# A change to a kernel

A Trainium2 kernel in Tile for eight cores. Each change is traced through the code before it is run; then its result is given, and at the end why.

## The inputs

From the reference program:

~~~python
kernel_name = 'mk_prb_d1_jaxref_r4_d49618'
~~~

The reference program's inputs, by name, type and shape, before any split over the cores:

~~~text
L0_attn_x: bfloat16 [8, 1024, 256]
L0_attn_W_in: bfloat16 [256, 512]
L0_attn_b_in: bfloat16 [512]
L0_attn_conv_w: bfloat16 [256, 1, 4]
L0_attn_conv_b: bfloat16 [256]
L0_attn_W_bc: bfloat16 [256, 32]
L0_attn_b_bc: bfloat16 [32]
L0_attn_W_dt: bfloat16 [256, 256]
L0_attn_b_dt: bfloat16 [256]
L0_attn_A_log: bfloat16 [256, 16]
L0_attn_D: bfloat16 [256]
L0_attn_W_out: bfloat16 [256, 256]
L0_attn_b_out: bfloat16 [256]
L0_attn_ln_g: bfloat16 [256]
L0_attn_ln_b: bfloat16 [256]
L0_ffn_gate_w: bfloat16 [256, 8]
L0_ffn_w1: bfloat16 [8, 256, 512]
L0_ffn_b1: bfloat16 [8, 512]
L0_ffn_ln1_g: bfloat16 [8, 512]
L0_ffn_ln1_b: bfloat16 [8, 512]
L0_ffn_w2: bfloat16 [8, 512, 256]
L0_ffn_b2: bfloat16 [8, 256]
L0_ffn_ln_g: bfloat16 [256]
L0_ffn_ln_b: bfloat16 [256]
~~~

## The kernel

This version passes the check below. Parts that the changes do not touch are left out, as marked.

~~~python
from concourse import bass, mybir
from concourse.masks import make_identity
BF = mybir.dt.bfloat16
F32 = mybir.dt.float32
I32 = mybir.dt.int32
U32 = mybir.dt.uint32
ALU = mybir.AluOpType
ACT = mybir.ActivationFunctionType
AX = mybir.AxisListType
ENG = mybir.EngineType
EPS = 1e-5
NT = 8
NS = 23
BATCHES = [list(range(0, 6)), list(range(6, 12)), list(range(12, 18)), list(range(18, 23))]
# ... lines 15 to 20 left out
def kernel(tc, ins, outs):
    nc = tc.nc
    V, S, G, T = nc.vector, nc.scalar, nc.gpsimd, nc.tensor
    dma = nc.sync.dma_start
    i_ = lambda n: ins["L0_" + n]
    with (
        tc.sbuf_pool(name="const", bufs=1) as cp,
        tc.sbuf_pool(name="work", bufs=1) as wp,
        tc.psum_pool(name="psum", bufs=1) as pp,
        tc.tile_pool(name="dram", bufs=1, space=bass.MemoryType.DRAM) as dp,
        tc.manual_schedule(engines={ENG.Activation, ENG.PE, ENG.DVE, ENG.Pool}),
    ):
        def pm(shape, dt, name):
            return pp.tile(shape, dt, name=name, bufs=4, tag="m")
        ident = cp.tile([128, 128], BF, name="ident")
        make_identity(nc, ident[:])
        eps_c = cp.tile([128, 1], F32, name="eps_c")
        V.memset(eps_c[:], EPS)
        ones = cp.tile([128, 128], BF, name="ones")
        V.memset(ones[:], 1.0)
        x_sb = cp.tile([128, NT, 256], BF, name="x_sb", tag="x_sb")
        xv = i_("attn_x")[0].rearrange("(k p) d -> p k d", p=128)
        w_in = cp.tile([128, 2, 512], BF, name="w_in")
        dma(out=x_sb[:, 0:2, :], in_=xv[:, 0:2, :])
        dma(out=x_sb[:, 2:4, :], in_=xv[:, 2:4, :])
# ... lines 46 to 75 stand in the diff
        ys_d = dp.tile([NS * 128, 256], BF, name="ys_d")
        dma(out=xs_d[:, :].rearrange("(j p) d -> p j d", p=128), in_=zt[:].unsqueeze(1).to_broadcast([128, NS, 256]))
        b1e = cp.tile([8, 512], BF, name="b1e")
# ... lines 79 to 86 stand in the diff
        V.memset(b_outr[:], 0.0)
        cwf = cp.tile([128, 2, 4], F32, name="cwf")
        G.tensor_copy(cwf[:], cw[:])
        dconv = cp.tile([128, 2, 4, 128], BF, name="dconv")
        for h in range(2):
            for j in range(4):
                G.tensor_scalar(dconv[:, h, j, :], ident[:], cwf[:, h, j:j + 1], None, op0=ALU.mult)
        cvf = cp.tile([128, 10], F32, name="cvf")
        G.tensor_copy(cvf[:], cv[:])
# ... lines 96 to 101 stand in the diff
        V.memset(mhalf[:], -0.5)
        mv = cp.tile([128, NT, 2], F32, name="mv")
# ... lines 104 to 113 stand in the diff
            V.reciprocal(rstd0[:, c * 4:c * 4 + 4], rstd0[:, c * 4:c * 4 + 4])
            for k in range(c * 4, c * 4 + 4):
                V.tensor_scalar(xn[:, k, :], x_sb[:, k, :], mv[:, k, 0:1], rstd0[:, k:k + 1], op0=ALU.subtract, op1=ALU.mult)
        def x_trans(c, kp, act):
            pt = pm([128, 2, 2, 128], BF, "pt")
            for kk in range(2):
                k = c * 4 + kp * 2 + kk
                for h in range(2):
                    T.transpose(pt[:, h, kk, :], xn[:, k, h * 128:(h + 1) * 128], ident[:])
            k0 = c * 4 + kp * 2
            o, p = xnT[:, :, k0 * 128:(k0 + 2) * 128], pt[:].rearrange("p h k t -> p h (k t)")
            S.activation(o, p, ACT.Identity) if act else V.tensor_copy(o, p)
# ... lines 126 to 130 left out
        uT = cp.tile([128, NT, 256], BF, name="uT")
        btok = cp.tile([128, NT, 16], F32, name="btok")
        cT = cp.tile([16, 1024], BF, name="cT")
        c_d = dp.tile([16, 1024], BF, name="c_d")
        cbc = {}
        def in_proj(c, o):
            p = pm([128, 512], F32, "pin")
            for k in range(2):
                T.matmul(p[:], w_in[:, k, o * 128:(o + 1) * 128], xnT[:, k, CS[c]], start=k == 0, stop=k == 1)
            return p
        def ssm_in(c, h, act):
            p = in_proj(c, h)
            o = xs[:, h, 3 + c * 512:3 + (c + 1) * 512]
            if act:
                S.activation(o, p[:], ACT.Identity, bias=b_in[:, h:h + 1])
            else:
                V.tensor_scalar(o, p[:], b_in[:, h:h + 1], None, op0=ALU.add)
        def conv(c, h):
            p = pm([128, 512], F32, "pcv")
            for j in range(4):
                T.matmul(p[:], dconv[:, h, j, :], xs[:, h, c * 512 + j:c * 512 + j + 512], start=j == 0, stop=j == 3)
            S.activation(xc[:, h, CS[c]], p[:], ACT.Silu, bias=conv_b[:, h:h + 1])
        def gate_in(c, o):
            p = in_proj(c, 2 + o)
            S.activation(gate[:, o, CS[c]], p[:], ACT.Silu, bias=b_in[:, 2 + o:3 + o])
        def c_proj(c, act):
            sl = CS[c]
            p = pm([128, 512], F32, "pct")
            for k in range(2):
                T.matmul(p[:16, :], w_bc[:, k, 16:32], xc[:, k, sl], start=k == 0, stop=k == 1)
            if act:
                S.activation(cT[:, sl], p[:16, :], ACT.Identity, bias=b_bccf[:, 0:1])
            else:
                V.tensor_scalar(cT[:, sl], p[:16, :], b_bccf[:, 0:1], None, op0=ALU.add)
            dma(out=c_d[:, sl], in_=cT[:, sl])
        def c_bcast(c, q):
            t = wp.tile([128, 4, 512], BF, name="cbc", bufs=4)
            dma(out=t[:], in_=c_d[q * 4:q * 4 + 4, CS[c]].partition_broadcast(128))
            cbc[c, q] = t
        def b_proj(c):
            pb = pm([128, 4, 16], F32, "pb")
            for k in range(4):
                tk = slice(c * 512 + k * 128, c * 512 + (k + 1) * 128)
                for kk in range(2):
                    T.matmul(pb[:, k, :], xc[:, kk, tk], w_bc[:, kk, 0:16], start=kk == 0, stop=False)
                T.matmul(pb[:, k, :], ones[:], b_bcr[:, 0:16], start=False, stop=True)
            V.tensor_copy(btok[:, c * 4:c * 4 + 4, :], pb[:])
        def dt_proj(c, h):
            sl = CS[c]
            p = pm([128, 512], F32, "pdt")
            for k in range(2):
                T.matmul(p[:], w_dt[:, k, h * 128:(h + 1) * 128], xc[:, k, sl], start=k == 0, stop=k == 1)
            S.activation(dt[:, h, sl], p[:], ACT.Softplus, bias=b_dt[:, h:h + 1])
        def u_mul(c, h):
            V.tensor_tensor(u[:, h, CS[c]], dt[:, h, CS[c]], xc[:, h, CS[c]], op=ALU.mult)
        def u_trans(c, kp, act):
            pt = pm([128, 2, 2, 128], BF, "ptu")
            for h in range(2):
                for kk in range(2):
                    k = c * 4 + kp * 2 + kk
                    T.transpose(pt[:, kk, h, :], u[:, h, k * 128:(k + 1) * 128], ident[:])
# ... lines 192 to 262 stand in the diff
            for e2 in e2s:
                V.memset(e2[:], 0.0)
                V.memset(e2[:, 0:1], 1.0)
        w_out = cp.tile([128, 2, 256], BF, name="w_out")
        def bcast(name, n):
            t = cp.tile([128, n], BF, name="bc_" + name)
            dma(out=t[:], in_=i_(name)[:].partition_broadcast(128))
            return t
        late = {}
        def late_loads():
            dma(out=b2e[:8, :], in_=i_("ffn_b2")[:, :])
            dma(out=brows[1:2], in_=i_("ffn_ln1_b")[:, :].unsqueeze(0))
            dma(out=w_out[:], in_=i_("attn_W_out")[:, :].rearrange("(k p) o -> p k o", p=128))
            dma(out=b_outr[0:1, :], in_=i_("attn_b_out")[:].unsqueeze(0))
            for n in ("attn_ln_g", "attn_ln_b", "ffn_ln_g", "ffn_ln_b"):
                late[n] = bcast(n, 256)
        def expert_biases():
            b1s = cp.tile([8, 2], F32, name="b1s")
            b2s = b1s
            V.tensor_reduce(b1s[:, 0:1], b1e[:], axis=AX.X, op=ALU.add)
            V.tensor_scalar(b1s[:, 0:1], b1s[:, 0:1], 1.0 / 512, None, op0=ALU.mult)
            V.tensor_scalar(b1e[:], b1e[:], b1s[:, 0:1], None, op0=ALU.subtract)
            V.tensor_reduce(b2s[:, 1:2], b2e[:8], axis=AX.X, op=ALU.add)
# ... lines 286 to 296 stand in the diff
            V.tensor_scalar(wos[:], wos[:], 1.0 / 256, None, op0=ALU.mult)
            for k in range(2):
                V.tensor_scalar(w_out[:, k, :], w_out[:, k, :], wos[:, k:k + 1], None, op0=ALU.subtract)
            bos = cp.tile([1, 1], F32, name="bos")
            V.tensor_reduce(bos[:], b_outr[0:1, :], axis=AX.X, op=ALU.add)
            V.tensor_scalar(bos[:], bos[:], 1.0 / 256, None, op0=ALU.mult)
            V.tensor_scalar(b_outr[0:1, :], b_outr[0:1, :], bos[:, 0:1], None, op0=ALU.subtract)
        xb = cp.tile([128, NT, 256], BF, name="xb")
        def residual():
            beb = cp.tile([128, 256], BF, name="beb")
            V.tensor_tensor(beb[:], late["attn_ln_b"][:], late["ffn_ln_b"][:], op=ALU.add)
            V.tensor_tensor(xb[:], x_sb[:], beb[:].unsqueeze(1).to_broadcast([128, NT, 256]), op=ALU.add)
        m8 = cp.tile([128, NT, 8], F32, name="m8")
        ix = cp.tile([128, NT, 8], U32, name="ix")
        ixf = cp.tile([128, NT, 2], F32, name="ixf")
        oh = cp.tile([128, NT * 2, 8], F32, name="oh")
        ohv = oh[:].rearrange("p (k s) e -> p k s e", s=2)
        mask = cp.tile([128, 9, 8], BF, name="mask")
        mf = mask[:].rearrange("p k e -> p (k e)")
        cum = cp.tile([128, 9, 8], F32, name="cum")
        pr = cp.tile([128, NT, 2, 8], F32, name="pr")
        pos = cp.tile([128, NT, 2], U32, name="pos")
        eti = cp.tile([1, NS], I32, name="eti")
        wts = cp.tile([128, NT, 2], F32, name="wts")
        combb = cp.tile([128, NT, 8], BF, name="combb")
        combT = cp.tile([128, NT, 128], BF, name="combT")
        def route_top():
# ... lines 324 to 329 stand in the diff
            V.tensor_tensor(oh[:], iota8[:].unsqueeze(1).to_broadcast([128, NT * 2, 8]), ixf[:].rearrange("p k s -> p (k s)").unsqueeze(2).to_broadcast([128, NT * 2, 8]), op=ALU.is_equal)
            V.tensor_tensor(mask[:, 0:8, :], ohv[:, :, 0, :], ohv[:, :, 1, :], op=ALU.add)
        def route_count():
            pc = pm([128, 9, 8], F32, "pc")
            pcf = pc[:].rearrange("p k e -> p (k e)")
            T.matmul(pcf, lst[:], mf, start=True, stop=False, skip_group_check=True)
            for s in range(1, 9):
                T.matmul(pcf[:, s * 8:72], ones[:], mf[:, 0:72 - s * 8], start=False, stop=s == 8, skip_group_check=True)
            V.tensor_copy(cum[:], pc[:])
        def route_pos():
            ti = cp.tile([128, 8], I32, name="ti")
            V.tensor_scalar(ti[:], cum[:, 8, :], 127.0, None, op0=ALU.add)
# ... lines 342 to 347 left out
            V.tensor_tensor_scan(tinc[:], one8[:], tf[:], 0.0, op0=ALU.mult, op1=ALU.add)
            base = cp.tile([128, 8], F32, name="base")
            V.tensor_tensor(base[:], tinc[:], tf[:], op=ALU.subtract)
            V.tensor_scalar(base[:], base[:], 128.0, None, op0=ALU.mult)
            V.tensor_tensor(cum[:, 0:8, :], cum[:, 0:8, :], base[:].unsqueeze(1).to_broadcast([128, 8, 8]), op=ALU.add)
            V.tensor_tensor(pr[:], ohv, cum[:, 0:8, :].unsqueeze(2).to_broadcast([128, 8, 2, 8]), op=ALU.mult)
            posf = cp.tile([128, NT, 2], F32, name="posf")
            V.tensor_reduce(posf[:], pr[:], axis=AX.X, op=ALU.add)
            V.tensor_copy(pos[:], posf[:])
            late["tinc"] = tinc
        def route_tiles():
            cmp = cp.tile([1, NS, 8], F32, name="cmp")
            V.tensor_tensor(cmp[:], late["tinc"][0:1, :].unsqueeze(1).to_broadcast([1, NS, 8]), iotas[:].unsqueeze(2).to_broadcast([1, NS, 8]), op=ALU.is_le)
            etf = cp.tile([1, NS], F32, name="etf")
            V.tensor_reduce(etf[:], cmp[:], axis=AX.X, op=ALU.add)
            V.tensor_scalar(eti[:], etf[:], 7.0, None, op0=ALU.min)
        def route_w1():
            V.tensor_tensor(wts[:, :, 1], m8[:, :, 1], m8[:, :, 0], op=ALU.subtract)
            S.activation(wts[:, :, 1], wts[:, :, 1], ACT.Exp)
        def route_w2():
            V.tensor_scalar(wts[:, :, 0], wts[:, :, 1], 1.0, None, op0=ALU.add)
            V.reciprocal(wts[:, :, 0], wts[:, :, 0])
            V.tensor_tensor(wts[:, :, 1], wts[:, :, 1], wts[:, :, 0], op=ALU.mult)
            V.tensor_tensor(pr[:], ohv, wts[:].unsqueeze(3).to_broadcast([128, NT, 2, 8]), op=ALU.mult)
            V.tensor_tensor(combb[:], pr[:, :, 0, :], pr[:, :, 1, :], op=ALU.add)
            V.memset(combT[:], 0.0)
        def route_comb():
            ptc = pm([128, NT, 128], BF, "ptc")
            for k in range(NT):
                T.transpose(ptc[:8, k, :], combb[:, k, :], ident[:])
            S.activation(combT[:8], ptc[:8], ACT.Identity)
        scat = []
        def scatter(k):
            for s in range(2):
                ii = G.indirect_dma_start(out=xs_d[:, :], out_offset=bass.IndirectOffsetOnAxis(ap=pos[:, k, s:s + 1], axis=0), in_=xn[:, k, :], in_offset=None)
                if scat:
                    tc.declare_no_dep(ii.ins, group="scat", reason="rows are distinct")
                tc.add_to_no_dep_group("scat", ii.ins)
                scat.append(ii)
# ... lines 387 to 397 stand in the diff
            if j == 0:
                state["ss", b] = wp.tile([128, 6], F32, name="ss", bufs=2)
            e = T.value_load(eti[0:1, i:i + 1], min_val=0, max_val=7)
            state["e", i] = e
            x = xg[b][:, j, :]
            pt = pm([128, 2, 128], BF, "pxt")
            for k in range(2):
                T.transpose(pt[:, k, :], x[:, k * 128:(k + 1) * 128], ident[:])
            xt = wp.tile([128, 2, 128], BF, name="xt", bufs=3)
            S.activation(xt[:], pt[:], ACT.Identity)
            state["xt", i] = xt
# ... lines 409 to 420 stand in the diff
            r = wp.tile([128, 6], F32, name="mr", bufs=2)
            G.tensor_scalar(t[:, :n], state["ss", b][:, :n], EPS, None, op0=ALU.add)
            G.tensor_tensor(r[:, :n], t[:, :n], mhalf[:, :n], op=ALU.pow)
            for j in range(n):
                G.tensor_tensor(e2s[j][:, 1:2], t[:, j:j + 1], r[:, j:j + 1], op=ALU.mult)
            state["r", b] = r
        def st_b(i):
            b, j = i // 6, i % 6
            dg = wp.tile([128, 128], BF, name="dg", bufs=2)
            V.tensor_scalar(dg[:], ident[:], state["r", b][:, j:j + 1], None, op0=ALU.mult)
            x = xg[b][:, j, :]
            px = pm([128, 3, 128], F32, "px")
            for k in range(2):
                T.matmul(px[:, k, :], x[:, k * 128:(k + 1) * 128], dg[:], start=True, stop=True)
            T.matmul(px[:, 2, :], e2s[j][:], dg[:], start=True, stop=True)
            xst = wp.tile([128, 3, 128], BF, name="xst", bufs=6)
            S.activation(xst[:], px[:], ACT.Identity)
            state["xst", i] = xst
        def st_c1(i):
            e, xst = state["e", i], state["xst", i]
            pt = pm([128, 4, 128], F32, "pmm")
# ... lines 442 to 448 stand in the diff
            state["gl", i] = gl
        def st_c2(i):
# ... lines 451 to 459 stand in the diff
            sq = wp.tile([128, 256], BF, name="sqn", bufs=2)
            ss = wp.tile([128, 1], F32, name="ssn", bufs=4)
            S.activation(sq[:], p[:], ACT.Square, scale=1.0 / 16, accum_out=ss[:])
            t = wp.tile([128, 1], F32, name="tn", bufs=4)
            r = wp.tile([128, 1], F32, name="rn", bufs=4)
            G.tensor_scalar(t[:], ss[:], EPS, None, op0=ALU.add)
            G.tensor_tensor(r[:], t[:], mhalf[:, 0:1], op=ALU.pow)
            return r
        def norm2(p, r, gb, k, out):
            o = wp.tile([128, 256], BF, name="o", bufs=2)
            V.scalar_tensor_tensor(o[:], p[:], r[:], gb[:], op0=ALU.mult, op1=ALU.mult)
            V.tensor_tensor(out[:, k, :], xb[:, k, :], o[:], op=ALU.add)
        def moe_get(k):
            yg_ = []
            for s in range(2):
                t = wp.tile([128, 256], BF, name="yge", bufs=6)
                G.indirect_dma_start(out=t[:], out_offset=None, in_=ys_d[:, :], in_offset=bass.IndirectOffsetOnAxis(ap=pos[:, k, s:s + 1], axis=0))
                yg_.append(t)
            state["yg", k] = yg_
        def moe_mm(k):
            p = pm([128, 256], F32, "pmo")
            T.matmul(p[:], combT[:, k, :], b2e[:], start=True, stop=False)
            T.matmul(p[:], ident[:], xn[:, k, :], start=False, stop=False)
            for s in range(2):
                dg = wp.tile([128, 128], BF, name="dgw", bufs=3)
                V.tensor_scalar(dg[:], ident[:], wts[:, k, s:s + 1], None, op0=ALU.mult)
                T.matmul(p[:], dg[:], state["yg", k][s][:], start=False, stop=s == 1)
            state["mo", k] = (p, norm1(p))
        def moe_fin(k, out):
            p, r = state["mo", k]
            norm2(p, r, late["ffn_ln_g"], k, out)
        def mam_mm(k):
            tk = slice(k * 128, (k + 1) * 128)
            p = pm([128, 256], F32, "pmo")
            for h in range(2):
                T.matmul(p[:], yg[:, h, tk], w_out[:, h, :], start=h == 0, stop=False)
            T.matmul(p[:], ones[:], b_outr[:], start=False, stop=False)
            T.matmul(p[:], ident[:], xn[:, k, :], start=False, stop=True)
            state["ma", k] = (p, norm1(p))
        def mam_fin(k, out):
            p, r = state["ma", k]
            norm2(p, r, late["attn_ln_g"], k, out)
# ... lines 502 to 506 left out
        def at(j, f, *a):
            plan.setdefault(j, []).append((f, a))
        def do_exp(j):
            c, h, n = steps[j]
            dA = wp.tile([128, 512], BF, name="dA", bufs=LOOK + 2)
            S.activation(dA[:], dt[:, h, CS[c]], ACT.Exp, scale=aneg[:, h, n:n + 1])
            dAs[j] = dA
        def do_bd(c, n):
            t = wp.tile([128, 4, 128], BF, name="bdiag", bufs=5)
            G.affine_select(out=t[:], in_=btok[:, c * 4:c * 4 + 4, n:n + 1].to_broadcast([128, 4, 128]), compare_op=ALU.is_equal, fill=0.0, base=0, pattern=[[0, 4], [-1, 128]], channel_multiplier=1)
            bd[c, n] = t
        def do_b(j):
            c, h, n = steps[j]
            p = pp.tile([128, 512], F32, name="bps", bufs=2)
            for k in range(4):
                T.matmul(p[:, k * 128:(k + 1) * 128], uT[:, c * 4 + k, h * 128:(h + 1) * 128], bd[c, n][:, k, :], start=True, stop=True)
            pbs[j] = p
        def do_scan(j):
            c, h, n = steps[j]
            hs = wp.tile([128, 512], BF, name="hs", bufs=4)
            V.tensor_tensor_scan(hs[:], dAs[j][:], pbs[j][:], 0.0 if c == 0 else hend[:, h, n:n + 1], op0=ALU.mult, op1=ALU.add)
            hss[j] = hs
        def do_c(j):
            c, h, n = steps[j]
            hc = wp.tile([128, 512], BF, name="hc", bufs=4)
            eng = V if j in DVEC else G
            eng.tensor_tensor(hc[:], hss[j][:], cbc[c, n // 4][:, n % 4, :], op=ALU.mult)
            hcs[j] = hc
            if c == 0:
                G.tensor_copy(hend[:, h, n:n + 1], hss[j][:, 511:512])
        def do_y(j):
            c, h, n = steps[j]
            if n == 0:
                pys[c, h] = pp.tile([128, 512], F32, name="y", bufs=2)
                T.matmul(pys[c, h][:], dD[:, h, :], xc[:, h, CS[c]], start=True, stop=False)
            py = pys[c, h]
# ... lines 543 to 618 stand in the diff
            ne += 1
        do_b(0)
        for j in range(64 + 6):
            lim = 0
            while j < 64 and ne < 64 and (ne <= j + 1 or (ne < j + LOOK and lim < 3 and j not in WIN)):
                do_exp(ne)
                ne += 1
                lim += 1
            if j + 1 < 64:
                do_b(j + 1)
            if j < 64:
                do_scan(j)
            if 1 <= j < 65:
                do_c(j - 1)
            nb = j // 2 + 2
            if j % 2 == 0 and nb < 32:
                do_bd(nb // 16, nb % 16)
            for f, a in plan.get(j, ()):
# ... lines 637 to 660 stand in the diff
~~~

## The check

Each version is built for the chip and then run in the instruction-level simulator with its race detector on. The run must end, and the outputs must be finite and agree with the reference within bounds. A version can fail by a data race, a semaphore race, a deadlock, NaN or inf, wrong values, a read of memory that it has not written, or a refusal by the build. The simulator fills memory that was never written with NaN and refuses most reads of bytes that still belong to an earlier tile. Tile gives a tile its slot at its first write; tiles of one tag take their slots in the order in which the code first writes them, while other ready work may be reordered; a deadlock over slots is found when the kernel is built.

## Change 1, to the kernel above

~~~diff
--- before.py
+++ after.py
@@ -46,30 +46,34 @@
         cw = cp.tile([128, 2, 4], BF, name="cw")
         dma(out=cw[:], in_=i_("attn_conv_w")[:, 0, :].rearrange("(k p) j -> p k j", p=128))
         dma(out=w_in[:], in_=i_("attn_W_in")[:, :].rearrange("(k p) o -> p k o", p=128))
+        a_log = cp.tile([128, 2, 16], BF, name="a_log")
+        dma(out=a_log[:], in_=i_("attn_A_log")[:, :].rearrange("(k p) n -> p k n", p=128))
         cv = cp.tile([128, 10], BF, name="cv")
         for nm, a, b in (("attn_b_in", 0, 4), ("attn_conv_b", 4, 6), ("attn_b_dt", 6, 8), ("attn_D", 8, 10)):
             dma(out=cv[:, a:b], in_=i_(nm)[:].rearrange("(k p) -> p k", p=128))
+        w1o = cp.tile([128, 2, 512], BF, name="w1o", tag="w1o")
+        dma(out=w1o[:], in_=i_("ffn_w1")[0].rearrange("(k p) h -> p k h", p=128))
         dma(out=x_sb[:, 4:8, :], in_=xv[:, 4:8, :])
+        w2o = cp.tile([128, 4, 256], BF, name="w2o", tag="w2o")
+        dma(out=w2o[:], in_=i_("ffn_w2")[0].rearrange("(k p) d -> p k d", p=128))
         w_bc = cp.tile([128, 2, 32], BF, name="w_bc")
         dma(out=w_bc[:], in_=i_("attn_W_bc")[:, :].rearrange("(k p) o -> p k o", p=128))
         w_dt = cp.tile([128, 2, 256], BF, name="w_dt")
         dma(out=w_dt[:], in_=i_("attn_W_dt")[:, :].rearrange("(k p) o -> p k o", p=128))
+        gate_w = cp.tile([128, 2, 8], BF, name="gate_w")
+        dma(out=gate_w[:], in_=i_("ffn_gate_w")[:, :].rearrange("(k p) o -> p k o", p=128))
         b_bcc = cp.tile([16, 1], BF, name="b_bcc")
         dma(out=b_bcc[:], in_=i_("attn_b_bc")[16:32].unsqueeze(1))
         b_bcr = cp.tile([128, 32], BF, name="b_bcr")
         V.memset(b_bcr[:], 0.0)
         dma(out=b_bcr[0:1, :], in_=i_("attn_b_bc")[:].unsqueeze(0))
-        a_log = cp.tile([128, 2, 16], BF, name="a_log")
-        dma(out=a_log[:], in_=i_("attn_A_log")[:, :].rearrange("(k p) n -> p k n", p=128))
-        w1o = cp.tile([128, 2, 512], BF, name="w1o", tag="w1o")
-        dma(out=w1o[:], in_=i_("ffn_w1")[0].rearrange("(k p) h -> p k h", p=128))
+        pid = nc.sync.partition_id()
         gown = cp.tile([128, 512], BF, name="gown")
-        pid = nc.sync.partition_id()
         dma(out=gown[:], in_=i_("ffn_ln1_g")[bass.ds(pid, 1), :].rearrange("o h -> (o h)").partition_broadcast(128))
-        w2o = cp.tile([128, 4, 256], BF, name="w2o", tag="w2o")
-        dma(out=w2o[:], in_=i_("ffn_w2")[0].rearrange("(k p) d -> p k d", p=128))
-        gate_w = cp.tile([128, 2, 8], BF, name="gate_w")
-        dma(out=gate_w[:], in_=i_("ffn_gate_w")[:, :].rearrange("(k p) o -> p k o", p=128))
+        b1row = cp.tile([128, 512], BF, name="b1row")
+        dma(out=b1row[:], in_=i_("ffn_b1")[bass.ds(pid, 1), :].rearrange("o h -> (o h)").partition_broadcast(128))
+        b1col = cp.tile([128, 4], BF, name="b1col")
+        dma(out=b1col[:], in_=i_("ffn_b1")[bass.ds(pid, 1), :].rearrange("o (j p) -> p (o j)", p=128))
         zt = cp.tile([128, 256], BF, name="zt")
         V.memset(zt[:], 0.0)
         xs_d = dp.tile([NS * 128, 256], BF, name="xs_d")
@@ -79,8 +83,7 @@
         dma(out=b1e[:], in_=i_("ffn_b1")[:, :])
         g1e = cp.tile([8, 512], BF, name="g1e")
         dma(out=g1e[:], in_=i_("ffn_ln1_g")[:, :])
-        brows = cp.tile([128, 8, 512], BF, name="brows")
-        V.memset(brows[:], 0.0)
+        brows = cp.tile([128, 8, 512], BF, name="brows", tag="brows")
         b2e = cp.tile([128, 256], BF, name="b2e")
         V.memset(b2e[:], 0.0)
         b_outr = cp.tile([128, 256], BF, name="b_outr")
@@ -96,6 +99,7 @@
         b_in, conv_b, b_dt, dvec = cvf[:, 0:4], cvf[:, 4:6], cvf[:, 6:8], cvf[:, 8:10]
         b_bccf = cp.tile([16, 1], F32, name="b_bccf")
         G.tensor_copy(b_bccf[:], b_bcc[:])
+        G.memset(brows[:], 0.0)
         xs = cp.tile([128, 2, 1027], BF, name="xs", tag="xs")
         V.memset(xs[:, :, 0:3], 0.0)
         mhalf = cp.tile([128, 8], F32, name="mhalf")
@@ -104,10 +108,12 @@
         xn = cp.tile([128, NT, 256], BF, name="xn")
         xnT = cp.tile([128, 2, 1024], BF, name="xnT", tag="xnT")
         rstd0 = cp.tile([128, NT], F32, name="rstd0")
+        sts = {}
         def ln_stats(k):
-            st = wp.tile([128, 6], F32, name="st", bufs=3)
-            V.bn_stats(st[:], x_sb[:, k, :])
-            V.bn_aggr(mv[:, k, :], st[:])
+            sts[k] = wp.tile([128, 6], F32, name="st", bufs=4)
+            V.bn_stats(sts[k][:], x_sb[:, k, :])
+        def ln_aggr(k):
+            V.bn_aggr(mv[:, k, :], sts[k][:])
         def ln_sqrt(c):
             S.activation(rstd0[:, c * 4:c * 4 + 4], mv[:, c * 4:c * 4 + 4, 1], ACT.Sqrt, bias=eps_c[:])
         def ln_apply(c):
@@ -192,71 +198,13 @@
             k0 = c * 4 + kp * 2
             o, p = uT[:, k0:k0 + 2, :], pt[:].rearrange("p k h t -> p k (h t)")
             S.activation(o, p, ACT.Identity) if act else V.tensor_copy(o, p)
-        for k in range(4):
-            ln_stats(k)
-        ln_sqrt(0)
-        ln_apply(0)
-        x_trans(0, 0, False)
-        x_trans(0, 1, True)
-        for k in range(4, 8):
-            ln_stats(k)
-        ln_sqrt(1)
-        ssm_in(0, 0, False)
-        ssm_in(0, 1, True)
-        junk = cp.tile([128, 1], F32, name="junk")
-        S.activation(junk[:], eps_c[:], ACT.Silu)
-        ln_apply(1)
-        pay = cp.tile([128, 3072], BF, name="pay", tag="pay")
-        w1c = pay[:, 0:1024].rearrange("p (k h) -> p k h", k=2)
-        w1g = pay[:, 1024:2048].rearrange("p (k h) -> p k h", k=2)
-        w2c = pay[:, 2048:3072].rearrange("p (k d) -> p k d", k=4)
-        rs = cp.tile([128, 6], F32, name="rs")
-        sqj = wp.tile([128, 512], BF, name="sq", bufs=1)
-        for k in range(2):
-            S.activation(sqj[:], w1o[:, k, :], ACT.Identity, scale=1.0 / 512, accum_out=rs[:, k:k + 1])
-        for k in range(4):
-            S.activation(sqj[:, 0:256], w2o[:, k, :], ACT.Identity, scale=1.0 / 256, accum_out=rs[:, 2 + k:3 + k])
-        conv(0, 0)
-        conv(0, 1)
-        x_trans(1, 0, False)
-        x_trans(1, 1, False)
-        for k in range(2):
-            V.tensor_scalar(w1c[:, k, :], w1o[:, k, :], rs[:, k:k + 1], None, op0=ALU.subtract)
-            V.tensor_tensor(w1g[:, k, :], w1c[:, k, :], gown[:], op=ALU.mult)
-        for k in range(4):
-            V.tensor_scalar(w2c[:, k, :], w2o[:, k, :], rs[:, 2 + k:3 + k], None, op0=ALU.subtract)
-        pg = pm([128, NT, 8], F32, "pg")
-        for k in range(NT):
-            for kk in range(2):
-                T.matmul(pg[:, k, :], xnT[:, kk, k * 128:(k + 1) * 128], gate_w[:, kk, :], start=kk == 0, stop=kk == 1)
-        lg = cp.tile([128, NT, 8], F32, name="lg")
-        V.tensor_copy(lg[:], pg[:])
-        c_proj(0, False)
-        c_bcast(0, 0)
-        dt_proj(0, 0)
-        dt_proj(0, 1)
-        b_proj(0)
-        u_mul(0, 0)
-        u_mul(0, 1)
-        aneg = cp.tile([128, 2, 16], F32, name="aneg")
-        S.activation(aneg[:], a_log[:], ACT.Exp)
-        V.tensor_scalar(aneg[:], aneg[:], -1.0, None, op0=ALU.mult)
-        u_trans(0, 0, False)
-        u_trans(0, 1, False)
-        wall = cp.tile([128, 3, 8, 1024], BF, name="wall", tag="wall")
-        gather = tc.collective(replica_groups=[list(range(8))], shared_outs=[wall[:]], sems=3)
-        def w_gather(q, cc):
-            cc.remote_dma_broadcast_einops(wall[:, q], pay[:, q * 1024:(q + 1) * 1024], remote_sem=cc.sems[q], repeat="R p f -> S p R f")
-            cc.wait_inc(cc.sems[q], 16, acquire=[wall[:, q]])
         lst = cp.tile([128, 128], BF, name="lst")
-        sel3 = cp.tile([128, 128], BF, name="sel3")
         iota8 = cp.tile([128, 8], F32, name="iota8")
         iotas = cp.tile([1, NS], F32, name="iotas")
         e2s = [cp.tile([128, 128], BF, name=f"e2_{i}") for i in range(6)]
         dD = cp.tile([128, 2, 128], BF, name="dD")
         def consts():
             G.affine_select(out=lst[:], in_=ones[:], compare_op=ALU.is_gt, fill=0.0, base=0, pattern=[[1, 128]], channel_multiplier=-1)
-            G.affine_select(out=sel3[:], in_=ones[:], compare_op=ALU.is_equal, fill=0.0, base=-2, pattern=[[0, 128]], channel_multiplier=1)
             G.iota(iota8[:], [[1, 8]], base=0, channel_multiplier=0, allow_small_or_imprecise_dtypes=True)
             G.iota(iotas[:], [[1, NS]], base=0, channel_multiplier=0, allow_small_or_imprecise_dtypes=True)
         def consts2():
@@ -286,11 +234,9 @@
             V.tensor_scalar(b2s[:, 1:2], b2s[:, 1:2], 1.0 / 256, None, op0=ALU.mult)
             V.tensor_scalar(b2e[:8], b2e[:8], b2s[:, 1:2], None, op0=ALU.subtract)
             V.tensor_tensor(g1e[:], g1e[:], b1e[:], op=ALU.mult)
-            b1_d = dp.tile([2, 8, 512], BF, name="b1_d")
-            dma(out=b1_d[0], in_=b1e[:])
-            dma(out=b1_d[1], in_=g1e[:])
-            dma(out=brows[2:3], in_=b1_d[0].unsqueeze(0))
-            dma(out=brows[0:1], in_=b1_d[1].unsqueeze(0))
+            b1_d = dp.tile([8, 512], BF, name="b1_d")
+            dma(out=b1_d[:], in_=g1e[:])
+            dma(out=brows[0:1], in_=b1_d[:].unsqueeze(0))
         def out_weights():
             wos = cp.tile([128, 2], F32, name="wos")
             V.tensor_reduce(wos[:], w_out[:], axis=AX.X, op=ALU.add)
@@ -324,6 +270,7 @@
             V.memset(mask[:, 8, :], 0.0)
             for k in range(NT):
                 V.max(m8[:, k, :], lg[:, k, :])
+            for k in range(NT):
                 V.max_index(ix[:, k, :], m8[:, k, :], lg[:, k, :])
         def route_mask():
             V.tensor_copy(ixf[:], ix[:, :, 0:2])
@@ -387,11 +334,114 @@
         xg = []
         def load_slots(b):
             tl = BATCHES[b]
-            t = cp.tile([128, len(tl), 256], BF, name=f"xg{b}", tag=["xg0", "xg1", "x_sb", "xnT"][b])
-            ld = dma(out=t[:], in_=xs_d[tl[0] * 128:(tl[-1] + 1) * 128, :].rearrange("(j p) d -> p j d", p=128))
+            t = cp.tile([128, len(tl), 258], BF, name=f"xg{b}")
+            G.memset(t[:, :, 256:257], 1.0)
+            ld = dma(out=t[:, :, 0:256], in_=xs_d[tl[0] * 128:(tl[-1] + 1) * 128, :].rearrange("(j p) d -> p j d", p=128))
             for sc in scat:
                 sync_dep(tc, ld, sc)
             xg.append(t)
+        pay = cp.tile([128, 516 + 2048], BF, name="pay", tag="pay")
+        mview = pay[:, 0:516].rearrange("p (k d) -> p k d", k=2)
+        w1g = pay[:, 516:1540].rearrange("p (k h) -> p k h", k=2)
+        w2c = pay[:, 1540:2564].rearrange("p (k d) -> p k d", k=4)
+        w1c = cp.tile([128, 2, 512], BF, name="w1c")
+        w1T = cp.tile([128, 4, 256], BF, name="w1T")
+        rs = cp.tile([128, 8], F32, name="rs")
+        b1cc = cp.tile([128, 4], BF, name="b1cc")
+        sqj = wp.tile([128, 512], BF, name="sqj", bufs=1)
+        def w1_sums():
+            for k in range(2):
+                S.activation(sqj[:], w1o[:, k, :], ACT.Identity, scale=1.0 / 512, accum_out=rs[:, k:k + 1])
+        def w2_sums():
+            for k in range(4):
+                S.activation(sqj[:, 0:256], w2o[:, k, :], ACT.Identity, scale=1.0 / 256, accum_out=rs[:, 2 + k:3 + k])
+            S.activation(sqj[:], b1row[:], ACT.Identity, scale=-1.0 / 512, accum_out=rs[:, 6:7])
+        def w1_centre():
+            for k in range(2):
+                V.tensor_scalar(w1c[:, k, :], w1o[:, k, :], rs[:, k:k + 1], None, op0=ALU.subtract)
+        def w_fold():
+            for k in range(2):
+                V.tensor_tensor(w1g[:, k, :], w1c[:, k, :], gown[:], op=ALU.mult)
+            for k in range(4):
+                V.tensor_scalar(w2c[:, k, :], w2o[:, k, :], rs[:, 2 + k:3 + k], None, op0=ALU.subtract)
+        def m_trans():
+            S.activation(sqj[:], b1row[:], ACT.Square, bias=rs[:, 6:7], accum_out=rs[:, 7:8])
+            V.tensor_scalar(b1cc[:], b1col[:], rs[:, 6:7], None, op0=ALU.add)
+            V.memset(mview[:, :, 257:258], 0.0)
+            V.tensor_scalar(mview[:, 0, 257:258], rs[:, 7:8], 1.0 / (512 * 128), None, op0=ALU.mult)
+            pt = pm([128, 4, 256], BF, "pwt")
+            for j in range(4):
+                for k in range(2):
+                    T.transpose(pt[:, j, k * 128:(k + 1) * 128], w1c[:, k, j * 128:(j + 1) * 128], ident[:])
+            S.activation(w1T[:], pt[:], ACT.Identity)
+        def m_mul():
+            for k in range(2):
+                p = pm([128, 256], F32, "pM")
+                pv = pm([128, 2], F32, "pv")
+                for j in range(4):
+                    T.matmul(p[:], w1T[:, j, k * 128:(k + 1) * 128], w1T[:, j, :], start=j == 0, stop=j == 3)
+                for j in range(4):
+                    T.matmul(pv[:, 0:1], w1T[:, j, k * 128:(k + 1) * 128], b1cc[:, j:j + 1], start=j == 0, stop=j == 3)
+                S.activation(mview[:, k, 0:256], p[:], ACT.Identity, scale=1.0 / 512)
+                S.activation(mview[:, k, 256:257], pv[:, 0:1], ACT.Identity, scale=2.0 / 512)
+        pg_ = {}
+        def gating():
+            pg = pm([128, NT, 8], F32, "pg")
+            for k in range(NT):
+                for kk in range(2):
+                    T.matmul(pg[:, k, :], xnT[:, kk, k * 128:(k + 1) * 128], gate_w[:, kk, :], start=kk == 0, stop=kk == 1)
+            pg_[0] = pg
+        lg = cp.tile([128, NT, 8], F32, name="lg")
+        aneg = cp.tile([128, 2, 16], F32, name="aneg")
+        junk = cp.tile([128, 1], F32, name="junk")
+        S.activation(aneg[:], a_log[:], ACT.Exp)
+        for k in range(4):
+            ln_stats(k)
+        for k in range(4):
+            ln_aggr(k)
+        ln_sqrt(0)
+        ln_apply(0)
+        w1_sums()
+        x_trans(0, 0, False)
+        x_trans(0, 1, True)
+        V.tensor_scalar(aneg[:], aneg[:], -1.0, None, op0=ALU.mult)
+        ssm_in(0, 0, False)
+        ssm_in(0, 1, True)
+        for k in range(4, 8):
+            ln_stats(k)
+        for k in range(4, 8):
+            ln_aggr(k)
+        ln_sqrt(1)
+        S.activation(junk[:], eps_c[:], ACT.Silu)
+        ln_apply(1)
+        conv(0, 0)
+        conv(0, 1)
+        w1_centre()
+        x_trans(1, 0, False)
+        x_trans(1, 1, False)
+        c_proj(0, False)
+        c_bcast(0, 0)
+        b_proj(0)
+        gating()
+        dt_proj(0, 0)
+        dt_proj(0, 1)
+        V.tensor_copy(lg[:], pg_[0][:])
+        consts()
+        route_top()
+        route_w1()
+        route_mask()
+        w2_sums()
+        u_mul(0, 0)
+        u_mul(0, 1)
+        u_trans(0, 0, False)
+        u_trans(0, 1, False)
+        walls = [cp.tile([128, 8, n], BF, name=f"wall{q}", tag=f"wall{q}") for q, n in enumerate((516, 1024, 1024))]
+        wm, wg, w2 = walls
+        gather = tc.collective(replica_groups=[list(range(8))], shared_outs=[w[:] for w in walls], sems=3)
+        def w_gather(q, cc):
+            o = pay[:, (0, 516, 1540)[q]:(516, 1540, 2564)[q]]
+            cc.remote_dma_broadcast_einops(walls[q][:], o, remote_sem=cc.sems[q], repeat="R p f -> S p R f")
+            cc.wait_inc(cc.sems[q], 16, acquire=[walls[q][:]])
         state = {}
         def st_a1(i):
             b, j = i // 6, i % 6
@@ -409,12 +459,12 @@
         def st_a2(i):
             b, j = i // 6, i % 6
             e, xt = state["e", i], state["xt", i]
-            ph = pm([128, 512], F32, "ph")
-            for k in range(2):
-                T.matmul(ph[:], xt[:, k, :], wall[:, 0, bass.ds(e, 1), k * 512:(k + 1) * 512], start=k == 0, stop=False)
-            T.matmul(ph[:], sel3[:], brows[:, bass.ds(e, 1), :], start=False, stop=True)
-            sq = wp.tile([128, 512], BF, name="sq", bufs=1)
-            S.activation(sq[:], ph[:], ACT.Square, scale=512 ** -0.5, accum_out=state["ss", b][:, j:j + 1])
+            ph = pm([128, 257], F32, "ph")
+            for k in range(2):
+                T.matmul(ph[:], xt[:, k, :], wm[:, bass.ds(e, 1), k * 258:k * 258 + 257], start=k == 0, stop=False)
+            T.matmul(ph[:, 256:257], ones[:], wm[:, bass.ds(e, 1), 257:258], start=False, stop=True)
+            sq = wp.tile([128, 257], BF, name="sq", bufs=1)
+            V.scalar_tensor_tensor(sq[:], ph[:], 1.0, xg[b][:, j, 0:257], op0=ALU.mult, op1=ALU.mult, accum_out=state["ss", b][:, j:j + 1])
         def st_r(b):
             n = len(BATCHES[b])
             t = wp.tile([128, 6], F32, name="mt", bufs=2)
@@ -442,7 +492,7 @@
             for j in range(4):
                 hj = slice(j * 128, (j + 1) * 128)
                 for k in range(2):
-                    T.matmul(pt[:, j, :], wall[:, 1, bass.ds(e, 1), k * 512 + j * 128:k * 512 + (j + 1) * 128], xst[:, k, :], start=k == 0, stop=False)
+                    T.matmul(pt[:, j, :], wg[:, bass.ds(e, 1), k * 512 + j * 128:k * 512 + (j + 1) * 128], xst[:, k, :], start=k == 0, stop=False)
                 T.matmul(pt[:, j, :], brows[:, bass.ds(e, 1), hj], xst[:, 2, :], start=False, stop=True)
             gl = wp.tile([128, 4, 128], BF, name="gl", bufs=2)
             S.activation(gl[:], pt[:], ACT.Gelu)
@@ -451,9 +501,11 @@
             e, gl = state["e", i], state["gl", i]
             py_ = pm([128, 256], F32, "pye")
             for j in range(4):
-                T.matmul(py_[:], gl[:, j, :], wall[:, 2, bass.ds(e, 1), j * 256:(j + 1) * 256], start=j == 0, stop=j == 3)
-            ye = wp.tile([128, 256], BF, name="ye", bufs=2)
-            V.tensor_copy(ye[:], py_[:])
+                T.matmul(py_[:], gl[:, j, :], w2[:, bass.ds(e, 1), j * 256:(j + 1) * 256], start=j == 0, stop=j == 3)
+            state["py", i] = py_
+        def st_c3(i):
+            ye = wp.tile([128, 256], BF, name="ye", bufs=3)
+            V.tensor_copy(ye[:], state["py", i][:])
             dma(out=ys_d[i * 128:(i + 1) * 128, :], in_=ye[:])
         ob = cp.tile([128, NT, 256], BF, name="ob", tag="pay")
         def norm1(p):
@@ -543,76 +595,93 @@
             T.matmul(py[:], ident[:], hcs[j][:], start=False, stop=n == 15)
             if n == 15:
                 V.tensor_tensor(yg[:, h, CS[c]], py[:], gate[:, h, CS[c]], op=ALU.mult)
-        DVEC = set(range(0, 64, 2)) | set(range(5, 17))
-        at(0, consts)
-        at(0, route_top)
-        at(0, route_w1)
-        at(1, route_mask)
-        at(2, route_count)
-        at(3, route_pos)
+        DVEC = set(range(0, 9)) | set(range(49, 64))
+        at(0, route_count)
+        at(1, route_pos)
+        at(1, m_trans)
+        at(2, m_mul)
+        at(2, w_fold)
         at(3, late_loads)
         for k in range(8):
-            at(4 + k, scatter, k)
-        at(4, route_tiles)
-        at(5, route_w2)
-        at(6, route_comb)
-        at(6, consts2)
-        at(11, lambda: [load_slots(b) for b in range(2)])
-        at(0, c_bcast, 0, 1)
-        at(1, c_bcast, 0, 2)
-        at(2, c_bcast, 0, 3)
-        at(6, ssm_in, 1, 0, True)
-        at(7, ssm_in, 1, 1, True)
-        at(8, conv, 1, 0)
-        at(9, conv, 1, 1)
-        at(10, gate_in, 0, 0)
-        at(10, gate_in, 0, 1)
-        at(11, gate_in, 1, 0)
-        at(11, gate_in, 1, 1)
-        at(12, dt_proj, 1, 0)
-        at(12, dt_proj, 1, 1)
-        at(13, u_mul, 1, 0)
-        at(13, u_mul, 1, 1)
-        at(13, c_proj, 1, True)
-        at(14, b_proj, 1)
-        at(14, u_trans, 1, 0, True)
-        at(15, u_trans, 1, 1, True)
-        at(9, expert_biases)
+            at(2 + (k * 3) // 4, scatter, k)
+        at(3, route_tiles)
+        at(3, route_w2)
+        at(4, route_comb)
+        at(4, consts2)
+        at(8, lambda: [load_slots(b) for b in range(4)])
+        at(3, c_bcast, 0, 1)
+        at(4, c_bcast, 0, 2)
+        at(5, c_bcast, 0, 3)
+        at(4, ssm_in, 1, 0, True)
+        at(5, ssm_in, 1, 1, True)
+        at(6, conv, 1, 0)
+        at(6, conv, 1, 1)
+        at(7, gate_in, 0, 0)
+        at(7, gate_in, 0, 1)
+        at(8, gate_in, 1, 0)
+        at(8, gate_in, 1, 1)
+        at(8, dt_proj, 1, 0)
+        at(8, dt_proj, 1, 1)
+        at(10, u_mul, 1, 0)
+        at(10, u_mul, 1, 1)
+        at(12, c_proj, 1, True)
+        at(13, b_proj, 1)
+        at(13, u_trans, 1, 0, True)
+        at(14, u_trans, 1, 1, True)
+        at(7, expert_biases)
         at(14, out_weights)
         at(15, residual)
-        at(16, lambda: [load_slots(b) for b in range(2, 4)])
         for q in range(4):
             at(18 + 3 * q, c_bcast, 1, q)
-        WIN = set(range(8, 13))
+        WIN = {5, 6, 7, 8}
         for b, tl in enumerate(BATCHES):
-            s0 = 16 + 9 * b
+            s0 = 10 + 9 * b
             for q, i in enumerate(tl):
-                a = s0 + [0, 0, 1, 2, 3, 4][q]
+                a = s0 + [0, 0, 1, 1, 2, 3][q]
                 at(a, st_a1, i)
                 at(a + 1, st_a2, i)
-                at(s0 + 7 + q // 2, st_b, i)
-                cs = s0 + 9 + [0, 1, 1, 2, 3, 3][q]
-                at(cs, st_c1, i)
-                at(cs + 1, st_c2, i)
-            at(s0 + 6, st_r, b)
-            WIN |= set(range(s0 + 9, s0 + 13))
+                at(s0 + 6 + q // 2, st_b, i)
+                at(s0 + 7 + q, st_c1, i)
+                at(s0 + 8 + q, st_c2, i)
+                at(s0 + 9 + q, st_c3, i)
+            at(s0 + 5, st_r, b)
+            WIN |= set(range(s0 + 7, s0 + 7 + len(tl)))
         for k in range(4):
             at(35 + k, mam_mm, k)
             at(36 + k, mam_fin, k, xb)
         for k in range(NT):
-            a = 58 + k
+            a = 51 + k
             at(a, moe_get, k)
-            at(a + 2, moe_mm, k)
-            at(a + 3, moe_fin, k, ob if k < 4 else xb)
-        cc = gather.__enter__()
-        w_gather(0, cc)
+            at(a + 3, moe_mm, k)
+            at(a + 4, moe_fin, k, ob if k < 4 else xb)
         for n in range(2):
             do_bd(0, n)
-        w_gather(1, cc)
         for h in range(2):
             G.tensor_scalar(dD[:, h, :], ident[:], dvec[:, h:h + 1], None, op0=ALU.mult)
-        at(2, w_gather, 2, cc)
-        at(2, lambda: gather.__exit__(None, None, None))
+        opened = {}
+        def open_gather():
+            opened["g"] = gather.__enter__()
+        def close_gather():
+            gather.__exit__(None, None, None)
+        at(3, open_gather)
+        at(3, lambda: w_gather(0, opened["g"]))
+        at(6, lambda: w_gather(1, opened["g"]))
+        at(8, lambda: w_gather(2, opened["g"]))
+        at(8, close_gather)
+        every = []
+        def open_send():
+            every.extend(cp.tile([128, 8, 512], BF, name=f"every{q}", tag=("wall0", "wall1", "wall2", "brows")[q]) for q in range(4))
+            opened["s"] = tc.collective(replica_groups=[list(range(8))], shared_outs=[t[:] for t in every], sems=4)
+            opened["f"] = opened["s"].__enter__()
+        def send(q):
+            opened["f"].remote_dma_broadcast_einops(every[q][:], ob[:, 2 * q:2 * q + 2, :].rearrange("p k d -> p (k d)"), remote_sem=opened["f"].sems[q], repeat="R p f -> S p R f")
+            opened["f"].wait_inc(opened["f"].sems[q], 16, acquire=[every[q][:]])
+            for k in range(2):
+                t0 = (2 * q + k) * 128
+                dma(out=outs[0][:, t0:t0 + 128, :].rearrange("r p d -> p r d"), in_=every[q][:, :, k * 256:(k + 1) * 256])
+        at(56, open_send)
+        at(60, send, 0)
+        at(62, send, 1)
         ne = 0
         while ne < LOOK // 2:
             do_exp(ne)
@@ -637,24 +706,15 @@
                 f(*a)
             if 3 <= j < 67:
                 do_y(j - 3)
-        every = cp.tile([128, 4, 8, 512], BF, name="every", tag="wall")
-        fin = tc.collective(replica_groups=[list(range(8))], shared_outs=[every[:]], sems=4)
-        cc = fin.__enter__()
-        def send(q):
-            cc.remote_dma_broadcast_einops(every[:, q], ob[:, 2 * q:2 * q + 2, :].rearrange("p k d -> p (k d)"), remote_sem=cc.sems[q], repeat="R p f -> S p R f")
-            cc.wait_inc(cc.sems[q], 16, acquire=[every[:, q]])
-            for k in range(2):
-                t0 = (2 * q + k) * 128
-                dma(out=outs[0][:, t0:t0 + 128, :].rearrange("r p d -> p r d"), in_=every[:, q, :, k * 256:(k + 1) * 256])
-        for k in range(4, 8):
-            mam_mm(k)
         for j in range(64 + 6, 80):
             for f, a in plan.get(j, ()):
                 f(*a)
-        send(0)
-        send(1)
         for k in range(4, 8):
-            mam_fin(k, ob)
-            if k % 2:
-                send(k // 2)
-        fin.__exit__(None, None, None)
+            mam_mm(k)
+            if k > 4:
+                mam_fin(k - 1, ob)
+                if k == 6:
+                    send(2)
+        mam_fin(7, ob)
+        send(3)
+        opened["s"].__exit__(None, None, None)
~~~

### Trace

1. The diff, hunk by hunk.
- Loads: `a_log`, `w1o`, `w2o`, `gate_w` move; `b1row` [128,512] and `b1col` [128,4] are new, indexed by `pid`.
- `brows` gets tag "brows", and its memset moves to Pool.
- `ln_stats` is split in two; "st" gets 4 bufs.
- The old preamble, `sel3` and `wall` go.
- `b1_d` becomes [8,512]; `brows` row 2 is no longer loaded.
- `route_top` has its loop split.
- `xg` tiles get 258 columns and their own tags. `pay` becomes 2564 columns (`mview` 516, `w1g`, `w2c`). `w1T`, `b1cc` and the functions `w1_sums` to `m_mul` are new; `w1c` gets a tile of its own and `rs` 8 columns. The preamble is reordered; three walls appear.
- `st_a2` uses a quadratic form, with a Vector instruction.
- `wg` and `w2` replace the wall slices; the `ye` copy moves to `st_c3`.
- The plan is retimed. Both collectives open inside the loop, and `every` becomes four tiles on the tags of the walls and `brows`.
- The tail is reordered.

2. Loads and `brows`. `rearrange("o (j p) -> p (o j)", p=128)` gives [128,4] and matches `b1col`. The broadcast gives [128,512] and matches `b1row`. Is a row of `brows` lost? `px[:,2,:]` is `e2s[j]` transposed times `dg`: row 0 is r, row 1 is sqrt(t)*r = 1, the others are 0. Only rows 0 and 1 are needed: `dma(out=brows[0:1], in_=b1_d[:].unsqueeze(0))` and the ln1_b load. Row 2 served `sel3` alone, which is gone. The Pool memset precedes both loads in the code, and Tile orders the overlapping writes.

3. Statistics. `sts[k]` for k=0..3 takes 4 slots, all read by `ln_aggr` before k=4 writes. Four bufs suffice.

4. Algebra of the variance. `M = w1c w1c^T / 512`: the lhsT `w1T[:, j, k*128:...]` has hidden rows on its partitions and the rhs is [128,256], summed over j=0..3. Column 256 is `2/512 * w1c b1cc`. Column 257 for k=0 is sum(b1c²)/(512*128), and `ones` sums it over 128 partitions, giving sum(b1c²)/512. `ph*x` over 257 columns, with x[256]=1, adds up to xMx + 2xv + c, the variance of the centred hidden row. `rs[:,6:7]` is minus the mean, by `scale=-1.0 / 512`, and is added both as a bias and with ALU.add. The values agree; bf16 rounding of M is a few parts in a thousand.

5. Bytes behind it. `mview` is 2 x 258: columns 0:256 and 256:257 are written by Activation for both k, and 257:258 by `V.memset(mview[:, :, 257:258], 0.0)`. All 516 columns are therefore written before the send at step 3. `w1g` and `w2c` come from `w_fold` at step 2. `w1c` comes from `w1_centre` before the loop, and `rs[:,2:7]` from `w2_sums` before it. In `xg`, columns 0:256 come from the load and 256 from `G.memset(t[:, :, 256:257], 1.0)`; column 257 is unwritten, but the read is `0:257`.

6. Is the new Vector instruction legal? `ph` is its only PSUM tensor, `xg` is bf16 in SBUF, `accum_out` is an fp32 SBUF column. The Trainium skill page on PSUM allows at most one tensor input from PSUM and any read dtype. The output is SBUF, both partition starts are 0, and 257 fp32 fit a bank of 512.

7. The accumulation group in `ph`. Two matmuls cover 0:257 with `stop=False`; then `T.matmul(ph[:, 256:257], ones[:], ..., start=False, stop=True)`. On the chip this is correct: the PSUM page has the bits set by the start matmul, so column 256 accumulates, and `last_mm` has no observable effect. Would a check object? `route_count` narrows a group in the same way, but passes `skip_group_check=True`; this one does not. No printed line says what that check requires, so a doubt stays open here.

8. Scatter and load. `at(2 + (k * 3) // 4, scatter, k)` gives steps 2,2,3,4,5,5,6,7. `pos` is written at step 1. `load_slots` for all four batches is at 8, so `scat` holds all 16 scatters and each gets its `sync_dep`. `xg` is first used at step 10. `x_sb` is no longer overwritten, so `residual` at 15 reads valid data.

9. Slots of the PSUM tag "m" (4). Tiles now held across steps are "pye" (`st_c2` to `st_c3`) and "pmo". At step 20 the order is c3(1), c2(2), c1(3), a2(6), a2(7), a1(8), a1(9), because lower q is registered first. One held "pye" leaves three slots, and each of those tiles has its reader issued at once.
At step 38: c3 frees one "pye"; pye, pmm, ph, ph, pxt, pxt follow while "pmo"(2) is held until `mam_fin`(2). Two are held and two turn over. A fixed rotation would put the second `ph` on the slot of "pmo"(2), whose reader stands behind that `ph`'s reader on Vector. Allocation is from a pool of free slots, however, and the freed slots of pmm and of the first `ph` are there. No cycle is found.

10. Other rotations. xt (3): at most two live between a1 and a2. xst (6): st_b at s0+6..8, last c1 at s0+12, next st_b at s0+15. gl (2): c2(q) precedes c1(q+1). yge (6): at step 54 `moe_mm`(0) precedes `moe_get`(3). ss (2): last a2 at s0+4, `st_r` at s0+5. `value_load` values: about 8 live at step 22, no more than the old spacing had.

11. Preamble and recurrence. `conv(1)` at 6 follows `ssm_in(1)` at 4 and 5. `dt_proj(1)` at 8 and `u_trans(1)` at 13 and 14 come long before step 32. `c_bcast`(0,1) at 3 precedes `do_c`(4) at step 5. `gate_in` at 7 and 8 precedes the gate product at step 18. `lg` is copied before `route_top`.

12. Collectives. The gather opens at 3, sends at 3, 6 and 8, and closes at 8; `wm` is first read at step 11, after `acquire=[walls[q][:]]`. Pool may wait inside this span, but the sends depend on Activation and Vector work of step 2, so no core waits on its own later work.
`every` opens at 56. Batch 3 has s0=37 with five tiles: last c1 at 48, c2 at 49, c3 at 50, so walls and `brows` have no later reader. Slot sizes: `wall0` is 516*8*2 = 8256 bytes against 8192. Peers' writes follow this core's ready signal, which the entry with `shared_outs` supplies.

13. Output. `ob` 0..3 is written at 55..58, and the sends at 60 and 62 follow. `xb` for k=4..7 is done at 59..62, and the tail then runs fin(4), fin(5), send(2), fin(6), fin(7), send(3). `ob` shares "pay", whose last read is the send at 8. `moe_get` at 51 follows the last `ys_d` store, emitted at 50.

14. Weighing. No certain fault follows from the lines. The riskiest new access is peers' writing `every` over the walls from step 56, closed by the last `st_c2` at step 49 and by `shared_outs`. The open doubts are the unskipped group in `ph` (step 7) and slot turnover (step 9). A pass is forecast.

Verdict before the run: it passes the check (chance of passing: 66 in 100).

### Result

The version passed the check.

## Why change 1 passed

A near version read memory that it had not written, or went out of bounds:

~~~text
concourse.bass_interp.WorkerFailure: Worker process crashed during simulation: 1 (exit code 1), 2 (exit code 1), 3 (exit code 1), 4 (exit code 1), 5 (exit code 1), 6 (exit code 1), 7 (exit code 1), 8 (exit code 1)
Worker 1 raised RuntimeError: Attempt to read data for sbuf tensor brows_163 (id: 27) accessed memory that's partially uninitialized
(The other workers' errors are in this exception's `raised`, and on stderr.)
~~~

From that version to this one:

~~~diff
--- before.py
+++ after.py
@@ -100,4 +100,5 @@
         b_bccf = cp.tile([16, 1], F32, name="b_bccf")
         G.tensor_copy(b_bccf[:], b_bcc[:])
+        G.memset(brows[:], 0.0)
         xs = cp.tile([128, 2, 1027], BF, name="xs", tag="xs")
         V.memset(xs[:, :, 0:3], 0.0)
~~~

The easiest place to break was `brows`. Its matmul operand, `brows[:, bass.ds(e, 1), hj]` in `st_c1`, spans all 128 partitions. Only two rows are ever loaded: `dma(out=brows[0:1], in_=b1_d[:].unsqueeze(0))` and the `brows[1:2]` load of `ffn_ln1_b`. The change removes `V.memset(brows[:], 0.0)` beside the tile and must replace it.

Partitions 2 to 127 meet zero rows of `xst[:, 2, :]`, because `e2s` is zero outside columns 0 and 1. That does not make them unneeded: the matmul still reads them, and zero times an unwritten NaN is NaN. `G.memset(brows[:], 0.0)` writes the whole tile. It precedes both loads in the code, so Tile orders the overlapping writes.

The near version lacks just that line, and its run stopped with `sbuf tensor brows_163` and "partially uninitialized". Partly written fits two loaded rows. The message does not print the reading instruction; likely it is this `st_c1` matmul, the only printed read of `brows` left once the `sel3` matmul is gone.

The later reuse of that slot by a piece of `every` starts at step 56, after the last `st_c1` at step 48.

On a chip. No chip run of this version is shown, and a pass in the simulator leaves that open.

The trace in hindsight. The forecast was right. Step 2 decided it, though incompletely: it saw that the Pool memset comes before both row loads, but its "Only rows 0 and 1 are needed" is false, since it treated rows 2 to 127 only as a matter of values. The matmul reads all 128 partitions, so the memset is needed even where the other operand is zero; step 14 ranked the walls as the riskiest access instead.

Step 9's list for step 38 holds. Batch 2 (s0=28) has q=1 in `st_c3`, q=2 in `st_c2` and q=3 in `st_c1`, and batch 3 (s0=37) has q=0 and 1 in `st_a2` and q=2 and 3 in `st_a1`. `mam_fin`(2) and then `mam_mm`(3) are registered after all of these, so in the code the next "pmo" comes only after the last read of "pmo"(2).

Step 11 is false in "the gate product at step 18", and it names the wrong user of `c_bcast`(0,1). The line that defines `steps` is left out, but `nb = j // 2 + 2` makes one `bd` block per two steps; if n advanced at every step, `do_b`(3) at step 2 would look up `bd[0, 3]` before it is made. So n is j // 2 in the first half: the gate products of c=0 stand in `do_y`(30) and `do_y`(31) at steps 33 and 34, and `c_bcast`(0,1) is first used by `do_c`(8) at step 9. The orders that step 11 concludes still hold.

The pass settles, for the build and simulator, step 7's doubt over the group in `ph` and step 9's over slots.

To carry over. When a change moves or drops the memset of a tile that is only partly loaded, compare the partitions each matmul operand spans with those written; zero rows in the other operand do not excuse unwritten ones.
